# A change to a kernel

A Trainium2 kernel in raw Bass. Each change is traced through the code before it is run; then its result is given, and at the end why.

## The inputs

From the reference program:

~~~python
kernel_name = 'mk_dlrm_tower_d1_rec_r8_f508f8'
~~~

The reference program's inputs, by name, type and shape:

~~~text
r_dense_features: float32 [512, 128]
ids: int32 [512, 26]
tbl_0: float32 [12500, 128]
tbl_1: float32 [1000, 128]
tbl_2: float32 [12500, 128]
tbl_3: float32 [125000, 128]
tbl_4: float32 [12500, 128]
tbl_5: float32 [12500, 128]
tbl_6: float32 [12500, 128]
tbl_7: float32 [1000, 128]
tbl_8: float32 [12500, 128]
tbl_9: float32 [1250, 128]
tbl_10: float32 [1000, 128]
tbl_11: float32 [12500, 128]
tbl_12: float32 [12500, 128]
tbl_13: float32 [1000, 128]
tbl_14: float32 [1000, 128]
tbl_15: float32 [1000, 128]
tbl_16: float32 [1250, 128]
tbl_17: float32 [1000, 128]
tbl_18: float32 [1250, 128]
tbl_19: float32 [12500, 128]
tbl_20: float32 [1000, 128]
tbl_21: float32 [1000, 128]
tbl_22: float32 [1250, 128]
tbl_23: float32 [1000, 128]
tbl_24: float32 [1000, 128]
tbl_25: float32 [1000, 128]
W_top1: float32 [607, 512]
b_top1: float32 [512]
W_top2: float32 [512, 256]
b_top2: float32 [256]
W_top3: float32 [256, 1]
~~~

## The kernel

This version passes the check below.

~~~python
import concourse.bass as bass
from concourse import mybir
from contextlib import ExitStack
P = 128
BATCH = 512
TILES = BATCH // P
DIM = 128
TABLES = 26
FEATURES = TABLES + 1
H1, H2 = 512, 256
ROWS = [12500, 1000, 12500, 125000, 12500, 12500, 12500, 1000, 12500, 1250, 1000, 12500, 12500,
        1000, 1000, 1000, 1250, 1000, 1250, 12500, 1000, 1000, 1250, 1000, 1000, 1000]
ONEHOT = [15, 20, 21, 22, 23, 24, 25]
OH_PARTS = 125
OH_PARTS_MAIN = 112
KEPT_RUNS = [(16, 1, 0), (21, 6, 1)]
MAX_CHUNKS = 10
PIECE = MAX_CHUNKS // 2
RAW_SLOTS = 3
PIECE_SLOTS = 2
OH_SLOTS = 3
GROUPS = [[17, 18, 19, 20], [12, 13, 14, 15], [8, 9, 10, 11], [4, 5, 6, 7], [0, 1, 2, 3]]
GPT = len(GROUPS)
GATHER_SLOTS = 3
SPG = 4
QUAD = 32
MOVING = FEATURES + 1
HALF_GROUPS = P // SPG // 2
GSTRIDE = 128
KT = (FEATURES + 3) // 4
ET_SLOTS = TILES - 1
NK = [min(KT, FEATURES - KT * q) for q in range(4)]
BIAS_ROW = 3 * QUAD + FEATURES
DENSE2 = DIM + FEATURES * TABLES // 2
def chunks(i):
    return ROWS[ONEHOT[i]] // OH_PARTS
def pair_row(g):
    return DIM + g * TABLES - g * (g - 1) // 2
def build(nc, dense, ids, tables, w1, b1, w2, b2, w3, out):
    fp32, f32r, i32 = mybir.dt.float32, mybir.dt.float32r, mybir.dt.int32
    ALU, ACT = mybir.AluOpType, mybir.ActivationFunctionType
    NOH = len(ONEHOT)
    PIECES = 2 * NOH
    NGROUPS = GPT * TILES
    first_chunk = [sum(chunks(j) for j in range(i)) for i in range(NOH + 1)]
    ctx = ExitStack()
    with ctx:
        def sb(name, shape, dt=fp32):
            return ctx.enter_context(nc.sbuf_tensor(name, shape, dt))
        def ps(name, shape, dt=fp32):
            return ctx.enter_context(nc.psum_tensor(name, shape, dt))
        def sem(name):
            return ctx.enter_context(nc.semaphore(name))
        ident = sb("ident", [P, P])
        ids_i = sb("ids_i", [P, TILES, TABLES], i32)
        ids_f = sb("ids_f", [P, TILES, TABLES])
        ids_bc = sb("ids_bc", [P, 2, BATCH], mybir.dt.float16)
        rowid = {c: sb(f"rowid{c}", [P, c]) for c in sorted({chunks(i) for i in range(NOH)})}
        dense_sb = sb("dense_sb", [P, TILES, DIM])
        gathered = sb("gathered", [P, GATHER_SLOTS, 4, DIM])
        et_hi = sb("et_hi", [P, ET_SLOTS, P * QUAD], f32r)
        et_lo = sb("et_lo", [P, ET_SLOTS, P * MOVING], f32r)
        keep_hi = sb("keep_hi", [P, NOH, P], f32r)
        keep_lo = sb("keep_lo", [P, NOH, P], f32r)
        tab_raw = sb("tab_raw", [P, RAW_SLOTS, PIECE * DIM])
        tab_hi = sb("tab_hi", [P, PIECE_SLOTS, PIECE * DIM], f32r)
        tab_lo = sb("tab_lo", [P, PIECE_SLOTS, PIECE * DIM], f32r)
        onehot = sb("onehot", [P, OH_SLOTS, BATCH], f32r)
        dense_hi = sb("dense_hi", [P, 2, P], f32r)
        dense_lo = sb("dense_lo", [P, 2, P], f32r)
        w_raw = sb("w_raw", [P, KT, H1])
        w1_hi = sb("w1_hi", [P, KT + 1, H1], f32r)
        w1_lo = sb("w1_lo", [P, KT + 1, H1], f32r)
        w2_hi = sb("w2_hi", [P, H1 // P, H2], f32r)
        w2_lo = sb("w2_lo", [P, H1 // P, H2], f32r)
        w3_bc = sb("w3_bc", [P, H2])
        b2_row = sb("b2_row", [1, H2])
        ones_row = sb("ones_row", [1, P])
        g_raw = sb("g_raw", [P, KT, P])
        g_hi = sb("g_hi", [P, KT, P], f32r)
        g_lo = sb("g_lo", [P, KT, P], f32r)
        h1_sb = sb("h1_sb", [P, H1])
        h1t_hi = sb("h1t_hi", [P, H1 // P, P], f32r)
        h1t_lo = sb("h1t_lo", [P, H1 // P, P], f32r)
        y = sb("y", [P, TILES])
        gram_ps = ps("gram_ps", [P, 4 * 512])
        trans_ps = ps("trans_ps", [P, 2, 512])
        mlp_ps = ps("mlp_ps", [P, H1])
        misc_ps = ps("misc_ps", [P, 512])
        ids_in = sem("ids_in")
        dense_in = sem("dense_in")
        tab_in = [sem(f"tab_in{s}") for s in range(RAW_SLOTS)]
        pairs_in = sem("pairs_in")
        w1_dense_in = sem("w1_dense_in")
        w2_in = sem("w2_in")
        small_in = sem("small_in")
        gather_in = [sem(f"gather_in{s}") for s in range(GATHER_SLOTS)]
        ident_zero = sem("ident_zero")
        pool_consts = sem("pool_consts")
        dve_consts = sem("dve_consts")
        ids_f_ready = sem("ids_f_ready")
        ids_ps_ready = sem("ids_ps_ready")
        ids_bc_ready = sem("ids_bc_ready")
        tab_hi_ready = sem("tab_hi_ready")
        tab_lo_ready = sem("tab_lo_ready")
        onehot_ready = sem("onehot_ready")
        chunk_done = sem("chunk_done")
        oh_done = sem("oh_done")
        oh_copied = sem("oh_copied")
        kept_hi_back = sem("kept_hi_back")
        kept_lo_back = sem("kept_lo_back")
        w_sum_ready = sem("w_sum_ready")
        w_hi_ready = sem("w_hi_ready")
        w_lo_ready = sem("w_lo_ready")
        trans_ready = sem("trans_ready")
        trans_hi_done = sem("trans_hi_done")
        trans_lo_done = sem("trans_lo_done")
        gram_ready = sem("gram_ready")
        moved_act = sem("moved_act")
        moved_dve = sem("moved_dve")
        g_hi_ready = sem("g_hi_ready")
        g_lo_ready = sem("g_lo_ready")
        h1_ready = sem("h1_ready")
        h1_relu = sem("h1_relu")
        h1t_ready = sem("h1t_ready")
        h1t_hi_ready = sem("h1t_hi_ready")
        h1t_lo_ready = sem("h1t_lo_ready")
        h2_ready = sem("h2_ready")
        y_ready = sem("y_ready")
        y_out = sem("y_out")
        def f32(ap):
            return ap.bitcast(fp32)
        def et_cols(et, t, f0, n):
            return et[:, t % ET_SLOTS, :].rearrange("p (n f) -> p f n", n=P)[:, f0:f0 + n, :]
        def et_feature(et, f):
            return et[:, :, :].rearrange("p t (n f) -> p t n f", n=P)[:, :, :, f]
        def et_stationary(t, j):
            return et_hi[:, t % ET_SLOTS, j * P:(j + 1) * P]
        def gram_block(s, q, nk):
            v = gram_ps[QUAD * s:QUAD * s + FEATURES, :].rearrange("p (j c) -> p c j", c=GSTRIDE)
            c0 = s * MOVING + KT * q
            return v[:, c0:c0 + nk, :]
        def g_block(s, q, nk, h):
            v = g_raw[QUAD * q:QUAD * q + FEATURES, 0:nk, :].rearrange("p k (j s) -> p k s j", s=SPG)
            return v[:, :, s, h * HALF_GROUPS:(h + 1) * HALF_GROUPS]
        pair_loads = [(w_raw[BIAS_ROW:BIAS_ROW + 1, KT - 1, :], b1.rearrange("(a n) -> a n", a=1))]
        for g in range(FEATURES - 1):
            n, r = FEATURES - 1 - g, pair_row(g)
            q, k = divmod(g, KT)
            pair_loads.append((w_raw[QUAD * q + g + 1:QUAD * q + FEATURES, k, :], w1[r:r + n, :]))
            q, k = divmod(g + 1, KT)
            n = NK[q] - k
            pair_loads.append((w_raw[QUAD * q + g:QUAD * q + g + 1, k:k + n, :],
                               w1[r:r + n, :].rearrange("(a k) n -> a k n", a=1)))
            if q < 3:
                r, m = r + n, 3 - q
                pair_loads.append((w_raw[QUAD * (q + 1) + g::QUAD, :, :],
                                   w1[r:r + m * KT, :].rearrange("(a k) n -> a k n", k=KT)))
        STAGE_DENSE, STAGE_W2 = KT, KT + 1
        NSTAGES = KT + 2
        w2_raw = w_raw[:, 2:4, :].rearrange("p a n -> p (a n)").rearrange("p (c n) -> p c n", n=H2)
        block = ctx.enter_context(nc.Block())
        @block.sync
        def _(sp):
            sp.dma_start(ids_i[:, :, :], ids.rearrange("(p t) s -> p t s", t=TILES)).then_inc(ids_in, 16)
            def load_piece(n):
                i, h = n // 2, n % 2
                c = chunks(i) // 2
                if n >= RAW_SLOTS:
                    sp.wait_ge(tab_lo_ready, n - RAW_SLOTS + 1)
                src = tables[ONEHOT[i]].rearrange("(p c) d -> p (c d)", p=OH_PARTS)
                src = src[:, h * c * DIM:(h + 1) * c * DIM]
                for a, b in ((0, OH_PARTS_MAIN), (OH_PARTS_MAIN, OH_PARTS)):
                    sp.dma_start(tab_raw[a:b, n % RAW_SLOTS, 0:c * DIM], src[a:b, :])\
                      .then_inc(tab_in[n % RAW_SLOTS], 16)
            for n in range(RAW_SLOTS):
                load_piece(n)
            sp.dma_start(dense_sb[:, :, :], dense.rearrange("(p t) d -> p t d", t=TILES)).then_inc(dense_in, 16)
            sp.dma_start(w3_bc[:, :], w3.rearrange("a b -> (a b)").partition_broadcast(P)).then_inc(small_in, 16)
            sp.dma_start(b2_row[:, :], b2.rearrange("(a n) -> a n", a=1)).then_inc(small_in, 16)
            sp.wait_ge(dve_consts, 1)
            per_piece = -(-len(pair_loads) // (PIECES - RAW_SLOTS - 1))
            for n in range(RAW_SLOTS, PIECES + 1):
                for dst, src in pair_loads[(n - RAW_SLOTS) * per_piece:(n - RAW_SLOTS + 1) * per_piece]:
                    sp.dma_start(dst, src).then_inc(pairs_in, 16)
                if n < PIECES:
                    load_piece(n)
            sp.wait_ge(w_lo_ready, 2)
            sp.dma_start(w_raw[:, 0, :], w1[0:DIM, :]).then_inc(w1_dense_in, 16)
            sp.dma_start(w_raw[:, 1, :], w1[DENSE2:DENSE2 + DIM, :]).then_inc(w1_dense_in, 16)
            sp.wait_ge(w_lo_ready, 4)
            sp.dma_start(w2_raw, w2.rearrange("(c p) n -> p c n", p=P)).then_inc(w2_in, 16)
            sp.wait_ge(y_ready, TILES)
            sp.dma_start(out.rearrange("(p t) a -> p (t a)", t=TILES), y[:, :]).then_inc(y_out, 16)
            sp.wait_ge(y_out, 16)
        @block.gpsimd
        def _(pool):
            pool.memset(ident[:, :], 0.0).then_inc(ident_zero, 1)
            pool.memset(g_raw[:, KT - 1, :], 0.0).then_inc(ident_zero, 1)
            for c, r in rowid.items():
                pool.iota(r[:, :], pattern=[[1, c]], base=0, channel_multiplier=c,
                          allow_small_or_imprecise_dtypes=True).then_inc(pool_consts, 1)
            pool.wait_ge(ident_zero, 2)
            pool.affine_select(out=ident[:, :], in_=ident[:, :], compare_op=ALU.not_equal, fill=1.0, base=0,
                               pattern=[[-1, P]], channel_multiplier=1).then_inc(pool_consts, 1)
            pool.affine_select(out=g_raw[:, KT - 1, :], in_=g_raw[:, KT - 1, :], compare_op=ALU.not_equal,
                               fill=0.5, base=-BIAS_ROW, pattern=[[0, P]], channel_multiplier=1)\
                .then_inc(pool_consts, 1)
            pool.wait_ge(ids_in, 16)
            for n in range(NGROUPS):
                t, fs = n // GPT, GROUPS[n % GPT]
                if n >= GATHER_SLOTS:
                    pool.wait_ge(trans_ready, n - GATHER_SLOTS + 1)
                for f in fs:
                    if f > 0:
                        pool.indirect_dma_start(
                            out=gathered[:, n % GATHER_SLOTS, f - fs[0], :], out_offset=None, in_=tables[f - 1],
                            in_offset=bass.IndirectOffsetOnAxis(ap=ids_i[:, t, f - 1:f], axis=0),
                        ).then_inc(gather_in[n % GATHER_SLOTS], 16)
        CONSTS = len(rowid) + 2
        gather_need, gather_count = [], [0] * GATHER_SLOTS
        for n in range(NGROUPS):
            gather_count[n % GATHER_SLOTS] += 16 * sum(f > 0 for f in GROUPS[n % GPT])
            gather_need.append(gather_count[n % GATHER_SLOTS])
        order = []
        for i in range(NOH):
            order += [("ids", i + 1)] if i + 1 < NOH else []
            order += [("piece", 2 * i), ("piece", 2 * i + 1), ("group", i)]
        order += [("gram", 0, 0), ("weights", 0), ("weights", 1), ("group", 7), ("gram", 0, 1), ("weights", 2),
                  ("weights", 3), ("weights", 4), ("weights", 5), ("weights", 6), ("kept",), ("group", 8),
                  ("weights", STAGE_DENSE), ("weights", STAGE_W2), ("mlp1", 0), ("group", 9),
                  ("gram", 1, 0), ("mlp2", 0), ("group", 10), ("gram", 1, 1), ("group", 11), ("mlp1", 1),
                  ("mlp2", 1), ("group", 12), ("group", 13), ("group", 14),
                  ("gram", 2, 0), ("gram", 2, 1), ("group", 15), ("mlp1", 2), ("group", 16), ("mlp2", 2),
                  ("group", 17), ("group", 18), ("group", 19), ("gram", 3, 0), ("gram", 3, 1),
                  ("mlp1", 3), ("mlp2", 3)]
        @block.tensor
        def _(pe):
            def broadcast_ids(i):
                if i == 0:
                    pe.wait_ge(ids_f_ready, 1)
                    pe.wait_ge(pool_consts, CONSTS)
                else:
                    pe.wait_ge(ids_bc_ready, i)
                for t in range(TILES):
                    s = ONEHOT[i]
                    last = nc.tensor.transpose(misc_ps[:, t * P:(t + 1) * P],
                                               ids_f[:, t, s:s + 1].broadcast_to([P, P]), ident[:, :])
                last.then_inc(ids_ps_ready, 1)
            def piece(n):
                i, h = n // 2, n % 2
                C = chunks(i)
                bank = (i % 2) * 1024
                if h == 0 and i >= 2:
                    pe.wait_ge(oh_copied, i - 1)
                pe.wait_ge(tab_lo_ready, n + 1)
                for c in range(h * C // 2, (h + 1) * C // 2):
                    x = first_chunk[i] + c
                    pe.wait_ge(onehot_ready, x + 1)
                    cc = c - h * C // 2
                    for part, src in enumerate((tab_hi, tab_lo)):
                        last = nc.tensor.matmul(gram_ps[:, bank + part * 512:bank + (part + 1) * 512],
                                                src[0:OH_PARTS, n % PIECE_SLOTS, cc * DIM:(cc + 1) * DIM],
                                                onehot[0:OH_PARTS, x % OH_SLOTS, :],
                                                start=(c == 0), stop=(c == C - 1))
                    last.then_inc(chunk_done, 1)
            def group(n):
                t, fs = n // GPT, GROUPS[n % GPT]
                if n == 0:
                    pe.wait_ge(dense_in, 16)
                if n >= 2:
                    pe.wait_ge(trans_lo_done, n - 1)
                pe.wait_ge(gather_in[n % GATHER_SLOTS], gather_need[n])
                for a, f in enumerate(fs):
                    src = gathered[:, n % GATHER_SLOTS, a, :] if f > 0 else dense_sb[:, t, :]
                    last = nc.tensor.transpose(trans_ps[:, n % 2, a * P:(a + 1) * P], src, ident[:, :])
                last.then_inc(trans_ready, 1)
            def gram(t, h):
                if (t, h) == (0, 0):
                    pe.wait_ge(oh_copied, NOH)
                    pe.wait_ge(dve_consts, 2)
                else:
                    pe.wait_ge(moved_act, 2 * t + h)
                    pe.wait_ge(moved_dve, 2 * t + h)
                if h == 0:
                    pe.wait_ge(trans_lo_done, GPT * (t + 1))
                if t == TILES - 1 and h == 0:
                    pe.wait_ge(kept_hi_back, 1)
                    pe.wait_ge(kept_lo_back, 1)
                for jj in range(HALF_GROUPS):
                    j = h * HALF_GROUPS + jj
                    dst = gram_ps[:, jj * GSTRIDE:jj * GSTRIDE + SPG * MOVING]
                    his = et_stationary(t, j).rearrange("p (s f) -> p s f", f=QUAD)[:, :, 0:MOVING]
                    los = et_lo[:, t % ET_SLOTS, j * SPG * MOVING:(j + 1) * SPG * MOVING]
                    nc.tensor.matmul(dst.rearrange("p (s f) -> p s f", f=MOVING), et_stationary(t, j), his,
                                     start=True, stop=False)
                    last = nc.tensor.matmul(dst, et_stationary(t, j), los, start=False, stop=True)
                last.then_inc(gram_ready, 1)
            def mlp1(t):
                if t == 0:
                    pe.wait_ge(w_lo_ready, NSTAGES)
                else:
                    pe.wait_ge(y_ready, t)
                parts = [(dense_hi[:, t % 2, :], dense_lo[:, t % 2, :], KT)]
                parts += [(g_hi[:, k, :], g_lo[:, k, :], k) for k in range(KT)]
                for n, (hi, lo, k) in enumerate(parts):
                    if n == 1:
                        pe.wait_ge(g_lo_ready, t + 1)
                    nc.tensor.matmul(mlp_ps[:, :], hi, w1_hi[:, k, :], start=(n == 0), stop=False)
                    nc.tensor.matmul(mlp_ps[:, :], hi, w1_lo[:, k, :], start=False, stop=False)
                    last = nc.tensor.matmul(mlp_ps[:, :], lo, w1_hi[:, k, :], start=False, stop=(n == KT))
                last.then_inc(h1_ready, 1)
            def mlp2(t):
                if t == 0:
                    pe.wait_ge(ids_bc_ready, NOH)
                    pe.wait_ge(small_in, 32)
                else:
                    pe.wait_ge(h1t_lo_ready, t)
                pe.wait_ge(h1_relu, t + 1)
                for c in range(H1 // P):
                    last = nc.tensor.transpose(misc_ps[:, c * P:(c + 1) * P], h1_sb[:, c * P:(c + 1) * P], ident[:, :])
                last.then_inc(h1t_ready, 1)
                h2_ps = mlp_ps[:, 0:H2]
                nc.tensor.matmul(h2_ps, ones_row[:, :], b2_row[:, :], start=True, stop=False)
                pe.wait_ge(h1t_lo_ready, t + 1)
                for c in range(H1 // P):
                    nc.tensor.matmul(h2_ps, h1t_hi[:, c, :], w2_hi[:, c, :], start=False, stop=False)
                    nc.tensor.matmul(h2_ps, h1t_hi[:, c, :], w2_lo[:, c, :], start=False, stop=False)
                    last = nc.tensor.matmul(h2_ps, h1t_lo[:, c, :], w2_hi[:, c, :], start=False,
                                            stop=(c == H1 // P - 1))
                last.then_inc(h2_ready, 1)
            steps = {"ids": broadcast_ids, "piece": piece, "group": group, "gram": gram, "mlp1": mlp1, "mlp2": mlp2}
            broadcast_ids(0)
            for kind, *at in order:
                if kind in steps:
                    steps[kind](*at)
        @block.scalar
        def _(act):
            def broadcast_ids(i):
                act.wait_ge(ids_ps_ready, i + 1)
                if i >= 2:
                    act.wait_ge(onehot_ready, first_chunk[i - 1])
                nc.scalar.activation(ids_bc[:, i % 2, :], misc_ps[:, :], ACT.Copy).then_inc(ids_bc_ready, 1)
            def split_piece(n):
                c = chunks(n // 2) // 2
                act.wait_ge(tab_in[n % RAW_SLOTS], 32 * (n // RAW_SLOTS + 1))
                if n >= PIECE_SLOTS:
                    m = n - PIECE_SLOTS
                    act.wait_ge(chunk_done, first_chunk[m // 2] + (m % 2 + 1) * chunks(m // 2) // 2)
                nc.scalar.activation(tab_hi[0:OH_PARTS, n % PIECE_SLOTS, 0:c * DIM],
                                     tab_raw[0:OH_PARTS, n % RAW_SLOTS, 0:c * DIM], ACT.Copy)\
                  .then_inc(tab_hi_ready, 1)
            def copy_onehot(i):
                f = ONEHOT[i] + 1
                act.wait_ge(chunk_done, first_chunk[i + 1])
                for n, (et, keep, scale) in enumerate(((et_hi, keep_hi, 0.5), (et_lo, keep_lo, 1.0))):
                    bank = gram_ps[:, (i % 2) * 1024 + n * 512:(i % 2) * 1024 + (n + 1) * 512]
                    nc.scalar.activation(et_feature(et, f),
                                         bank[:, 0:ET_SLOTS * P].rearrange("p (t n) -> p t n", n=P), ACT.Copy,
                                         scale=scale)
                    last = nc.scalar.activation(keep[:, i, :], bank[:, ET_SLOTS * P:], ACT.Copy, scale=scale)
                last.then_inc(oh_copied, 1)
            def piece(n):
                if n + 1 < PIECES:
                    split_piece(n + 1)
                if n % 2 == 1:
                    copy_onehot(n // 2)
            def group(n):
                t, fs = n // GPT, GROUPS[n % GPT]
                act.wait_ge(trans_ready, n + 1)
                if fs[0] == 0:
                    if t >= 2:
                        act.wait_ge(h1_ready, t - 1)
                    nc.scalar.activation(dense_hi[:, t % 2, :], trans_ps[:, n % 2, 0:P], ACT.Copy)
                nc.scalar.activation(et_cols(et_hi, t, fs[0], len(fs)),
                                     trans_ps[:, n % 2, 0:len(fs) * P].rearrange("p (f n) -> p f n", n=P), ACT.Copy,
                                     scale=0.5).then_inc(trans_hi_done, 1)
            def weights(w):
                if w < KT:
                    act.wait_ge(pairs_in, 16 * len(pair_loads))
                    src, dst, scale = w_raw[:, w, :], w1_hi[:, w, :], 2.0
                elif w == STAGE_DENSE:
                    act.wait_ge(w_sum_ready, 1)
                    src, dst, scale = w_raw[:, 0, :], w1_hi[:, KT, :], 1.0
                else:
                    act.wait_ge(w2_in, 16)
                    src, dst, scale = w2_raw, w2_hi[:, :, :], 1.0
                nc.scalar.activation(dst, src, ACT.Copy, scale=scale).then_inc(w_hi_ready, 1)
            def gram(t, h):
                act.wait_ge(gram_ready, 2 * t + h + 1)
                if t == 0 and h == 0:
                    act.wait_ge(dve_consts, 3)
                elif h == 0:
                    act.wait_ge(g_lo_ready, t)
                for s in (0, 1):
                    for q in range(4):
                        last = nc.scalar.activation(g_block(s, q, NK[q], h), gram_block(s, q, NK[q]), ACT.Copy)
                last.then_inc(moved_act, 1)
                if h == 1:
                    act.wait_ge(pool_consts, CONSTS)
                    act.wait_ge(moved_act, 2 * t + 2)
                    act.wait_ge(moved_dve, 2 * t + 2)
                    if t > 0:
                        act.wait_ge(h1_ready, t)
                    nc.scalar.activation(g_hi[:, :, :], g_raw[:, :, :], ACT.Copy).then_inc(g_hi_ready, 1)
            def mlp1(t):
                act.wait_ge(h1_ready, t + 1)
                if t > 0:
                    act.wait_ge(h1t_ready, t)
                nc.scalar.activation(h1_sb[:, :], mlp_ps[:, :], ACT.Relu).then_inc(h1_relu, 1)
            def mlp2(t):
                act.wait_ge(h1t_ready, t + 1)
                if t > 0:
                    act.wait_ge(h2_ready, t)
                nc.scalar.activation(h1t_hi[:, :, :], misc_ps[:, :].rearrange("p (c n) -> p c n", n=P), ACT.Copy)\
                  .then_inc(h1t_hi_ready, 1)
            def kept():
                act.wait_ge(gram_ready, 2)
                for f0, n, i0 in KEPT_RUNS:
                    last = nc.scalar.activation(et_cols(et_hi, TILES - 1, f0, n), f32(keep_hi[:, i0:i0 + n, :]),
                                                ACT.Copy)
                last.then_inc(kept_hi_back, 1)
            steps = {"ids": broadcast_ids, "piece": piece, "group": group, "weights": weights, "gram": gram,
                     "mlp1": mlp1, "mlp2": mlp2, "kept": kept}
            broadcast_ids(0)
            split_piece(0)
            for kind, *at in order:
                steps[kind](*at)
        @block.vector
        def _(dve):
            def split_piece(n):
                c = chunks(n // 2) // 2
                dve.wait_ge(tab_hi_ready, n + 1)
                nc.vector.tensor_tensor(tab_lo[0:OH_PARTS, n % PIECE_SLOTS, 0:c * DIM],
                                        tab_raw[0:OH_PARTS, n % RAW_SLOTS, 0:c * DIM],
                                        f32(tab_hi[0:OH_PARTS, n % PIECE_SLOTS, 0:c * DIM]), ALU.subtract)\
                  .then_inc(tab_lo_ready, 1)
            def onehots(i, h):
                if h == 0:
                    dve.wait_ge(ids_bc_ready, i + 1)
                C = chunks(i)
                for c in range(h * C // 2, (h + 1) * C // 2):
                    x = first_chunk[i] + c
                    if x >= OH_SLOTS:
                        dve.wait_ge(chunk_done, x - OH_SLOTS + 1)
                    nc.vector.tensor_scalar(onehot[0:OH_PARTS, x % OH_SLOTS, :], ids_bc[0:OH_PARTS, i % 2, :],
                                            rowid[C][0:OH_PARTS, c:c + 1], None, ALU.is_equal)\
                      .then_inc(onehot_ready, 1)
            def piece(n):
                if n + 1 < PIECES:
                    split_piece(n + 1)
                    onehots((n + 1) // 2, (n + 1) % 2)
            def group(n):
                t, fs = n // GPT, GROUPS[n % GPT]
                dve.wait_ge(trans_hi_done, n + 1)
                if fs[0] == 0:
                    if t >= 2:
                        dve.wait_ge(h1_ready, t - 1)
                    nc.vector.tensor_tensor(dense_lo[:, t % 2, :], trans_ps[:, n % 2, 0:P],
                                            f32(dense_hi[:, t % 2, :]), ALU.subtract)
                nc.vector.scalar_tensor_tensor(
                    out=et_cols(et_lo, t, fs[0], len(fs)), in0=f32(et_cols(et_hi, t, fs[0], len(fs))), scalar=-2.0,
                    in1=trans_ps[:, n % 2, 0:len(fs) * P].rearrange("p (f n) -> p f n", n=P),
                    op0=ALU.mult, op1=ALU.add).then_inc(trans_lo_done, 1)
            def weights(w):
                if w == STAGE_DENSE:
                    dve.wait_ge(w1_dense_in, 32)
                    nc.vector.tensor_tensor(w_raw[:, 0, :], w_raw[:, 0, :], w_raw[:, 1, :], ALU.add)\
                      .then_inc(w_sum_ready, 1)
                dve.wait_ge(w_hi_ready, w + 1)
                if w < KT:
                    src, hi, lo, scale = w_raw[:, w, :], w1_hi[:, w, :], w1_lo[:, w, :], 2.0
                elif w == STAGE_DENSE:
                    src, hi, lo, scale = w_raw[:, 0, :], w1_hi[:, KT, :], w1_lo[:, KT, :], 1.0
                else:
                    src, hi, lo, scale = w2_raw, w2_hi[:, :, :], w2_lo[:, :, :], 1.0
                nc.vector.scalar_tensor_tensor(out=lo, in0=src, scalar=scale, in1=f32(hi), op0=ALU.mult,
                                               op1=ALU.subtract).then_inc(w_lo_ready, 1)
            def gram(t, h):
                dve.wait_ge(gram_ready, 2 * t + h + 1)
                if t > 0 and h == 0:
                    dve.wait_ge(g_hi_ready, t)
                for s in (2, 3):
                    for q in range(4):
                        last = nc.vector.tensor_copy(g_block(s, q, NK[q], h), gram_block(s, q, NK[q]))
                last.then_inc(moved_dve, 1)
                if h == 1:
                    dve.wait_ge(moved_dve, 2 * t + 2)
                    dve.wait_ge(g_hi_ready, t + 1)
                    nc.vector.tensor_tensor(g_lo[:, :, :], g_raw[:, :, :], f32(g_hi[:, :, :]), ALU.subtract)\
                      .then_inc(g_lo_ready, 1)
            def mlp2(t):
                dve.wait_ge(h1t_hi_ready, t + 1)
                nc.vector.tensor_tensor(h1t_lo[:, :, :], misc_ps[:, :].rearrange("p (c n) -> p c n", n=P),
                                        f32(h1t_hi[:, :, :]), ALU.subtract).then_inc(h1t_lo_ready, 1)
                dve.wait_ge(h2_ready, t + 1)
                if t == 0:
                    dve.wait_ge(small_in, 32)
                nc.vector.scalar_tensor_tensor(out=mlp_ps[:, H2:2 * H2], in0=mlp_ps[:, 0:H2], scalar=0.0, in1=w3_bc[:, :],
                                               op0=ALU.max, op1=ALU.mult, accum_out=y[:, t:t + 1])\
                  .then_inc(y_ready, 1)
            nc.vector.memset(w_raw[:, :, :], 0.0).then_inc(dve_consts, 1)
            dve.wait_ge(ids_in, 16)
            nc.vector.tensor_copy(ids_f[:, :, :], ids_i[:, :, :]).then_inc(ids_f_ready, 1)
            for et, f in ((et_hi, QUAD), (et_lo, MOVING)):
                nc.vector.memset(f32(et[:, :, :]).rearrange("p t (n f) -> p (t n) f", f=f)[:, :, FEATURES:], 0.0)
            nc.vector.memset(ones_row[:, :], 1.0).then_inc(dve_consts, 1)
            nc.vector.memset(g_raw[:, 0:KT - 1, :], 0.0).then_inc(dve_consts, 1)
            def kept():
                dve.wait_ge(gram_ready, 2)
                dve.wait_ge(oh_copied, NOH)
                for f0, n, i0 in KEPT_RUNS:
                    last = nc.vector.tensor_copy(et_cols(et_lo, TILES - 1, f0, n), f32(keep_lo[:, i0:i0 + n, :]))
                last.then_inc(kept_lo_back, 1)
            steps = {"piece": piece, "group": group, "weights": weights, "gram": gram, "mlp2": mlp2, "kept": kept}
            dve.wait_ge(pool_consts, CONSTS)
            split_piece(0)
            onehots(0, 0)
            for kind, *at in order:
                if kind in steps:
                    steps[kind](*at)
def kernel(**inputs):
    import numpy as _np
    import concourse.bacc as _bacc
    from concourse import mybir as _mybir
    from concourse.bass_utils import run_bass_kernel_spmd as _run
    nc = _bacc.Bacc("TRN2", target_bir_lowering=False, num_devices=1)
    arrays, aps = {}, {}
    for name, value in inputs.items():
        a = _np.ascontiguousarray(value)
        arrays[f"in_{name}"] = a
        aps[name] = nc.dram_tensor(f"in_{name}", a.shape, _mybir.dt.from_np(a.dtype), kind="ExternalInput").ap()
    out = nc.dram_tensor("out_y", (BATCH, 1), _mybir.dt.float32, kind="ExternalOutput").ap()
    build(nc, aps["r_dense_features"], aps["ids"], [aps[f"tbl_{s}"] for s in range(TABLES)],
          aps["W_top1"], aps["b_top1"], aps["W_top2"], aps["b_top2"], aps["W_top3"], out)
    return _run(nc, [arrays], core_ids=[0]).results[0]["out_y"]
~~~

## The check

Each version is built for the chip and then run in the instruction-level simulator with its race detector on. The run must end, and the outputs must be finite and agree with the reference within bounds. A version can fail by a data race, a semaphore race, a deadlock, NaN or inf, wrong values, a read of memory that it has not written, or a refusal by the build. The simulator fills memory that was never written with NaN and refuses most reads of bytes that still belong to an earlier tile.

## Change 1, to the kernel above

~~~diff
--- before.py
+++ after.py
@@ -12,12 +12,12 @@
         1000, 1000, 1000, 1250, 1000, 1250, 12500, 1000, 1000, 1250, 1000, 1000, 1000]
 ONEHOT = [15, 20, 21, 22, 23, 24, 25]
 OH_PARTS = 125
-OH_PARTS_MAIN = 112
 KEPT_RUNS = [(16, 1, 0), (21, 6, 1)]
 MAX_CHUNKS = 10
 PIECE = MAX_CHUNKS // 2
 RAW_SLOTS = 3
 PIECE_SLOTS = 2
+PAIR_LOADS_PER_PIECE = 4
 OH_SLOTS = 3
 GROUPS = [[17, 18, 19, 20], [12, 13, 14, 15], [8, 9, 10, 11], [4, 5, 6, 7], [0, 1, 2, 3]]
 GPT = len(GROUPS)
@@ -69,6 +69,7 @@
         dense_hi = sb("dense_hi", [P, 2, P], f32r)
         dense_lo = sb("dense_lo", [P, 2, P], f32r)
         w_raw = sb("w_raw", [P, KT, H1])
+        w_mask = sb("w_mask", [P, KT])
         w1_hi = sb("w1_hi", [P, KT + 1, H1], f32r)
         w1_lo = sb("w1_lo", [P, KT + 1, H1], f32r)
         w2_hi = sb("w2_hi", [P, H1 // P, H2], f32r)
@@ -90,7 +91,8 @@
         ids_in = sem("ids_in")
         dense_in = sem("dense_in")
         tab_in = [sem(f"tab_in{s}") for s in range(RAW_SLOTS)]
-        pairs_in = sem("pairs_in")
+        above_in = sem("above_in")
+        below_in = sem("below_in")
         w1_dense_in = sem("w1_dense_in")
         w2_in = sem("w2_in")
         small_in = sem("small_in")
@@ -143,19 +145,17 @@
         def g_block(s, q, nk, h):
             v = g_raw[QUAD * q:QUAD * q + FEATURES, 0:nk, :].rearrange("p k (j s) -> p k s j", s=SPG)
             return v[:, :, s, h * HALF_GROUPS:(h + 1) * HALF_GROUPS]
-        pair_loads = [(w_raw[BIAS_ROW:BIAS_ROW + 1, KT - 1, :], b1.rearrange("(a n) -> a n", a=1))]
+        above_loads, below_loads = [], []
+        for f in range(FEATURES - 1):
+            q, k = divmod(f + 1, KT)
+            r = pair_row(f) - k
+            above_loads.append((w_raw[QUAD * q + f::QUAD, :, :],
+                                w1[r:r + (4 - q) * KT, :].rearrange("(a k) n -> a k n", k=KT)))
         for g in range(FEATURES - 1):
-            n, r = FEATURES - 1 - g, pair_row(g)
             q, k = divmod(g, KT)
-            pair_loads.append((w_raw[QUAD * q + g + 1:QUAD * q + FEATURES, k, :], w1[r:r + n, :]))
-            q, k = divmod(g + 1, KT)
-            n = NK[q] - k
-            pair_loads.append((w_raw[QUAD * q + g:QUAD * q + g + 1, k:k + n, :],
-                               w1[r:r + n, :].rearrange("(a k) n -> a k n", a=1)))
-            if q < 3:
-                r, m = r + n, 3 - q
-                pair_loads.append((w_raw[QUAD * (q + 1) + g::QUAD, :, :],
-                                   w1[r:r + m * KT, :].rearrange("(a k) n -> a k n", k=KT)))
+            below_loads.append((w_raw[QUAD * q + g + 1:QUAD * q + FEATURES, k, :],
+                                w1[pair_row(g):pair_row(g) + FEATURES - 1 - g, :]))
+        below_loads.append((w_raw[BIAS_ROW:BIAS_ROW + 1, KT - 1, :], b1.rearrange("(a n) -> a n", a=1)))
         STAGE_DENSE, STAGE_W2 = KT, KT + 1
         NSTAGES = KT + 2
         w2_raw = w_raw[:, 2:4, :].rearrange("p a n -> p (a n)").rearrange("p (c n) -> p c n", n=H2)
@@ -170,21 +170,26 @@
                     sp.wait_ge(tab_lo_ready, n - RAW_SLOTS + 1)
                 src = tables[ONEHOT[i]].rearrange("(p c) d -> p (c d)", p=OH_PARTS)
                 src = src[:, h * c * DIM:(h + 1) * c * DIM]
-                for a, b in ((0, OH_PARTS_MAIN), (OH_PARTS_MAIN, OH_PARTS)):
-                    sp.dma_start(tab_raw[a:b, n % RAW_SLOTS, 0:c * DIM], src[a:b, :])\
-                      .then_inc(tab_in[n % RAW_SLOTS], 16)
+                sp.dma_start(tab_raw[0:OH_PARTS, n % RAW_SLOTS, 0:c * DIM], src).then_inc(tab_in[n % RAW_SLOTS], 16)
             for n in range(RAW_SLOTS):
                 load_piece(n)
             sp.dma_start(dense_sb[:, :, :], dense.rearrange("(p t) d -> p t d", t=TILES)).then_inc(dense_in, 16)
             sp.dma_start(w3_bc[:, :], w3.rearrange("a b -> (a b)").partition_broadcast(P)).then_inc(small_in, 16)
             sp.dma_start(b2_row[:, :], b2.rearrange("(a n) -> a n", a=1)).then_inc(small_in, 16)
             sp.wait_ge(dve_consts, 1)
-            per_piece = -(-len(pair_loads) // (PIECES - RAW_SLOTS - 1))
-            for n in range(RAW_SLOTS, PIECES + 1):
-                for dst, src in pair_loads[(n - RAW_SLOTS) * per_piece:(n - RAW_SLOTS + 1) * per_piece]:
-                    sp.dma_start(dst, src).then_inc(pairs_in, 16)
-                if n < PIECES:
-                    load_piece(n)
+            for n in range(RAW_SLOTS, PIECES):
+                a = (n - RAW_SLOTS) * PAIR_LOADS_PER_PIECE
+                for dst, src in above_loads[a:a + PAIR_LOADS_PER_PIECE]:
+                    sp.dma_start(dst, src).then_inc(above_in, 16)
+                b = a - len(above_loads)
+                if 0 <= b < PAIR_LOADS_PER_PIECE:
+                    sp.wait_ge(above_in, 16 * len(above_loads))
+                if b >= 0:
+                    for dst, src in below_loads[b:b + PAIR_LOADS_PER_PIECE]:
+                        sp.dma_start(dst, src).then_inc(below_in, 16)
+                load_piece(n)
+            for dst, src in below_loads[(PIECES - RAW_SLOTS) * PAIR_LOADS_PER_PIECE - len(above_loads):]:
+                sp.dma_start(dst, src).then_inc(below_in, 16)
             sp.wait_ge(w_lo_ready, 2)
             sp.dma_start(w_raw[:, 0, :], w1[0:DIM, :]).then_inc(w1_dense_in, 16)
             sp.dma_start(w_raw[:, 1, :], w1[DENSE2:DENSE2 + DIM, :]).then_inc(w1_dense_in, 16)
@@ -200,12 +205,19 @@
             for c, r in rowid.items():
                 pool.iota(r[:, :], pattern=[[1, c]], base=0, channel_multiplier=c,
                           allow_small_or_imprecise_dtypes=True).then_inc(pool_consts, 1)
-            pool.wait_ge(ident_zero, 2)
+            pool.memset(w_mask[:, :], 2.0).then_inc(ident_zero, 1)
+            pool.wait_ge(ident_zero, 3)
             pool.affine_select(out=ident[:, :], in_=ident[:, :], compare_op=ALU.not_equal, fill=1.0, base=0,
                                pattern=[[-1, P]], channel_multiplier=1).then_inc(pool_consts, 1)
             pool.affine_select(out=g_raw[:, KT - 1, :], in_=g_raw[:, KT - 1, :], compare_op=ALU.not_equal,
                                fill=0.5, base=-BIAS_ROW, pattern=[[0, P]], channel_multiplier=1)\
                 .then_inc(pool_consts, 1)
+            for q in range(4):
+                m = w_mask[:, 0:NK[q]]
+                if q > 0:
+                    pool.wait_ge(pool_consts, len(rowid) + 2 + q)
+                pool.affine_select(out=m, in_=m, compare_op=ALU.not_equal, fill=0.0, base=-(QUAD + KT) * q,
+                                   pattern=[[-1, NK[q]]], channel_multiplier=1).then_inc(pool_consts, 1)
             pool.wait_ge(ids_in, 16)
             for n in range(NGROUPS):
                 t, fs = n // GPT, GROUPS[n % GPT]
@@ -217,7 +229,7 @@
                             out=gathered[:, n % GATHER_SLOTS, f - fs[0], :], out_offset=None, in_=tables[f - 1],
                             in_offset=bass.IndirectOffsetOnAxis(ap=ids_i[:, t, f - 1:f], axis=0),
                         ).then_inc(gather_in[n % GATHER_SLOTS], 16)
-        CONSTS = len(rowid) + 2
+        CONSTS = len(rowid) + 2 + 4
         gather_need, gather_count = [], [0] * GATHER_SLOTS
         for n in range(NGROUPS):
             gather_count[n % GATHER_SLOTS] += 16 * sum(f > 0 for f in GROUPS[n % GPT])
@@ -343,7 +355,7 @@
                 nc.scalar.activation(ids_bc[:, i % 2, :], misc_ps[:, :], ACT.Copy).then_inc(ids_bc_ready, 1)
             def split_piece(n):
                 c = chunks(n // 2) // 2
-                act.wait_ge(tab_in[n % RAW_SLOTS], 32 * (n // RAW_SLOTS + 1))
+                act.wait_ge(tab_in[n % RAW_SLOTS], 16 * (n // RAW_SLOTS + 1))
                 if n >= PIECE_SLOTS:
                     m = n - PIECE_SLOTS
                     act.wait_ge(chunk_done, first_chunk[m // 2] + (m % 2 + 1) * chunks(m // 2) // 2)
@@ -377,8 +389,9 @@
                                      scale=0.5).then_inc(trans_hi_done, 1)
             def weights(w):
                 if w < KT:
-                    act.wait_ge(pairs_in, 16 * len(pair_loads))
-                    src, dst, scale = w_raw[:, w, :], w1_hi[:, w, :], 2.0
+                    act.wait_ge(pool_consts, CONSTS)
+                    act.wait_ge(below_in, 16 * len(below_loads))
+                    src, dst, scale = w_raw[:, w, :], w1_hi[:, w, :], w_mask[:, w:w + 1]
                 elif w == STAGE_DENSE:
                     act.wait_ge(w_sum_ready, 1)
                     src, dst, scale = w_raw[:, 0, :], w1_hi[:, KT, :], 1.0
@@ -469,7 +482,7 @@
                       .then_inc(w_sum_ready, 1)
                 dve.wait_ge(w_hi_ready, w + 1)
                 if w < KT:
-                    src, hi, lo, scale = w_raw[:, w, :], w1_hi[:, w, :], w1_lo[:, w, :], 2.0
+                    src, hi, lo, scale = w_raw[:, w, :], w1_hi[:, w, :], w1_lo[:, w, :], w_mask[:, w:w + 1]
                 elif w == STAGE_DENSE:
                     src, hi, lo, scale = w_raw[:, 0, :], w1_hi[:, KT, :], w1_lo[:, KT, :], 1.0
                 else:
~~~

### Trace

1. The diff, hunk by hunk.
   - Constants: `OH_PARTS_MAIN` goes and `PAIR_LOADS_PER_PIECE = 4` comes.
   - SBUF: new `w_mask` [P, 7] fp32.
   - Semaphores: `pairs_in` becomes `above_in` and `below_in`.
   - Load lists: `pair_loads` becomes `above_loads` (wide rows) and `below_loads` (columns plus bias), both into `w_raw`.
   - SP `load_piece`: one DMA of 125 partitions into `tab_raw`, on `tab_in`.
   - SP loop: above loads first, then a wait, then below loads, plus a tail.
   - Pool: memset of `w_mask`, `ident_zero` wait 3, four `affine_select`s on `pool_consts`.
   - `CONSTS` grows by 4.
   - ACT: `tab_in` multiple 16; `weights` waits on `pool_consts` and `below_in`, with `w_mask` as scale.
   - DVE: `weights` takes `w_mask` as scalar.

2. Space. The growth is 28 bytes per partition, but the total is near the limit.
   - ident, ids_i, ids_f, ids_bc, rowid: 512+416+416+2048+72 = 3464.
   - dense_sb and gathered: 8192, giving 11656.
   - et_hi 49152 and et_lo 43008, giving 103816.
   - keeps 7168, tab_raw 7680, tab_hi/lo 10240, onehot 6144, giving 135048.
   - dense_hi/lo 2048, w_raw 14336, w1 pair 32768, w2 pair 8192, giving 192392.
   - w3_bc, b2_row, ones_row: 2560. g tiles 10752, h1_sb 2048, h1t 4096, y 16, giving 211864.

   With `w_mask` the sum is 211892. The Trainium skill's SBUF page gives about 208 KiB usable. It fits with about 900 bytes left, leaving room for small alignment of the mask.

3. `load_piece`. Can the single DMA disagree with its wait? Piece 0 gives slot 0 a value of 16; piece 3 gives 32; piece 12 gives 80. ACT waits `16 * (n // RAW_SLOTS + 1)`, which is 16, 32 and 80. Piece 3 is issued only after `tab_lo_ready` reaches 1, which follows ACT's wait on piece 0, so two loads never share a slot semaphore in flight. The source is 125 rows of `c * DIM` elements, matching the destination. This closes.

4. `above_loads` values. `KT` is 7 and `NK` is [7, 7, 7, 6].
   - f=0: q=0, k=1, r=127; partitions 0, 32, 64, 96 take rows 127 to 154. Column 0 of partition 0 holds row 127, which is surplus; feature 1 gets row 128, which is right.
   - f=13: q=2, k=0; partitions 77 and 109 take 14 rows from `pair_row(13)` = 388, with no surplus on the left.
   - f=25: q=3, k=5, r=478-5=473; partition 121 takes rows 473 to 479.

   W1 has 479+128 = 607 rows, so nothing is out of bounds. Each f has its own partitions, so above loads do not overlap one another. The surplus in column 6 of quadrant 3 meets `g_raw` that Pool zeroed, since `NK[3]` is 6 and the fill of 0.5 touches only partition 123.

5. `below_loads` values. Load g writes column g below the diagonal: g=0 writes partitions 1 to 26, column 0; g=25 writes partition 122, column 4. These replace the surplus with h<f left by the above loads. The overwrite needs order, because DMAs on one queue are not ordered by the queue (the Trainium skill, DMA page). `sp.wait_ge(above_in, 16 * len(above_loads))` is the ordering line; all 26 above loads must have been issued before it. The memset is ordered by the `dve_consts` wait before the loop.

6. The SP loop by hand. `len(above_loads)` is 26, `len(below_loads)` is 26+1 = 27, `PIECES` is 14, so n runs 3 to 13.
   - n=3: a=0, above[0:4], b=-26; no below load.
   - n=8: a=20, above[20:24], b=-6.
   - n=9: a=24, above[24:28] gives two loads and completes 26; b=-2, so both `if`s are false.
   - n=10: a=28, b=2. `0 <= b < 4` holds, and the wait for 416 can be met. The slice is below[2:6].
   - n=11: below[6:10]. n=12: below[10:14]. n=13: a=40, b=14, below[14:18].
   - Tail: start 11*4-26 = 18, so below[18:27], nine loads.

   Are below[0] and below[1] issued anywhere? The trip n=9 would have to issue them, but `if b >= 0` is false for b=-2, and the next slice starts at 2. No other line walks the list. The issued count is 16+9 = 25, not 27.

7. The consequence of that count. Each load adds 16, so `below_in` reaches 400 at most. ACT in `weights(0)` executes `act.wait_ge(below_in, 16 * len(below_loads))`, which is 432. `below_in` has no other incrementer: only the loop and the tail name it. ACT therefore never passes `weights(0)`. DVE then waits at `w_hi_ready` 1 for ever, and SP stops at `sp.wait_ge(w_lo_ready, 2)`. `weights(0)` follows `("gram", 0, 0)` in `order` and runs on every schedule.

8. Can an earlier wait hang first? SP's table loads depend on `tab_lo_ready`, produced before any `weights` step, and piece 13 is issued in the loop. The `above_in` wait at n=10 is satisfied by 26 issued DMAs. The one-hot phase and `gram(0, 0)` need nothing from `below_in`, so execution does reach `weights(0)`.

9. The mask. The memset to 2.0 is the third increment of `ident_zero`, and Pool waits for 3 before any select. Before select q the wait is `len(rowid) + 2 + q`, exactly the number of increments issued so far (2 iotas, 2 selects, q mask selects), so each is uniquely met. The zeroed cells are p = 39q+k: 0 to 6, 39 to 45, 78 to 84, 117 to 122. Those are the diagonals f = 7q+k. Partition 123 column 6 would be hit only with k=6 in q=3, and `NK[3]` = 6 stops at k=5, so the bias keeps 2.0.

10. Operand legality. The Trainium skill's ScalarE page allows scale as a `[128,1]` per-partition pointer, and `w_mask[:, w:w + 1]` is that shape in SBUF. DVE's scalar is an fp32 `[P, 1]` operand starting at partition 0, as are its tensor inputs. ACT waits `pool_consts` itself; DVE waits `CONSTS` before its first step. Whether the builder objects to a pointer scale with `ACT.Copy` is not settled by a printed line, and gives no basis for a refusal.

11. Weighing. The mask, the above loads, the table load and the space all close. The two skipped column loads would by themselves leave wrong weights, but that is never observed, since the same omission starves `below_in` at 400 against 432. No race is found before it. The forecast is a hang at ACT's first `weights` wait, certain on every schedule.

Verdict before the run: it deadlocks (chance of passing: 2 in 100).

### Result

The version deadlocked.

~~~text
DeadlockException: Deadlock detected!
simulate(): machine quiescent with 52 timeline(s) still parked — deadlock:
  core 0 I-1345: parked on SemWait { wait: SyncWait { sync_type: semaphore, id: 106, ant_name: Some("below_in"), wait_mode: sem_ge_imm, wait_value: Some(432), wait_reg: None }, receive_overhead_ns: 8 }
  core 0 I-135: parked on SemWait { wait: SyncWait { sync_type: semaphore, id: 129, ant_name: Some("w_lo_ready"), wait_mode: sem_ge_imm, wait_value: Some(2), wait_reg: None }, receive_overhead_ns: 0 }
  core 0 I-1692: parked on SemWait { wait: SyncWait { sync_type: semaphore, id: 128, ant_name: Some("w_hi_ready"), wait_mode: sem_ge_imm, wait_value: Some(1), wait_reg: None }, receive_overhead_ns: 7 }
[cut]
~~~

## Trying a fix

Steps 6 and 7 found it: I-1345, ACT's `weights(0)`, waits for `below_in` 432 of a possible 400; I-135 and I-1692 wait behind it. The repair must issue `below_loads[0:2]` at n=9, with the `above_in` wait before them, hence a clipped slice and a shifted window.

~~~diff
--- before.py
+++ after.py
@@ -183,8 +183,8 @@
                     sp.dma_start(dst, src).then_inc(above_in, 16)
                 b = a - len(above_loads)
-                if 0 <= b < PAIR_LOADS_PER_PIECE:
+                if -PAIR_LOADS_PER_PIECE < b <= 0:
                     sp.wait_ge(above_in, 16 * len(above_loads))
-                if b >= 0:
-                    for dst, src in below_loads[b:b + PAIR_LOADS_PER_PIECE]:
+                if b > -PAIR_LOADS_PER_PIECE:
+                    for dst, src in below_loads[max(b, 0):b + PAIR_LOADS_PER_PIECE]:
                         sp.dma_start(dst, src).then_inc(below_in, 16)
                 load_piece(n)
~~~

At n=9, b=-2: the last two above loads are issued, SP waits for 416, then `below_loads[0:2]` go out. The trips n=10 to 13 issue 16 more and the tail nine, so 27 loads bring `below_in` to 432. Every overwrite still follows the wait. The remaining risk is what the hang hid: the pointer scale with `ACT.Copy` and the mask's values. The diagonals and bias check out by hand, so a pass is likely. Chance of passing: 92 in 100.

The patched version passed the check.

The pass confirms that with the clipped slice and shifted window all 27 below loads are issued and every wait is met; the patched version was not run on a chip. The patch cures the fault: the two missing column loads now reach `w_raw`. It keeps all parts of the change, and the `above_in` wait moves one trip earlier, to n=9, before `load_piece(9)`. The shifted wait condition and the clipped slice were not run apart.

## Why change 1 failed

The rule is semaphore arithmetic from the code: a wait for at least a count can pass only if the increments of the issued DMAs add up to at least that count, and no line outside the loop and its tail increments `below_in`. Before the change one list, `pair_loads`, was walked in adjoining slices from index 0, so no second list could begin in mid-batch and lose its first entries.

By the code a chip would hang too at this wait; not run.

The trace in hindsight. Steps 6 and 7 decided it, and they hold. The passing run of the patched version settles the doubts left open: `w_mask` fits in SBUF (step 2), and a pointer scale with `ACT.Copy` is accepted by the build and the simulator (step 10). It also supports, in the simulator, the mask and the above-before-below order of steps 4, 5 and 9. Step 9 is loose in one place: the `pool_consts` wait stands only before the selects with `q > 0`, and the select at q=0 rests on the `ident_zero` wait. The wrong weights named in step 11, from the two skipped columns, were not observed: those loads are issued in the patched version, and their absence alone was not run.

To carry over. When two lists are issued in fixed-size batches through an offset such as `a - len(first)`, run the trip where the first list ends in mid-batch, and compare the number of DMAs really issued with the waited value divided by 16.
